# A change to a kernel

A Trainium2 kernel in raw Bass. Each change is traced through the code before it is run; then its result is given, and at the end why.

## The inputs

From the reference program:

~~~python
kernel_name = 'mk_perceiver_d2_seqx_r2_5acb4f'
~~~

The reference program's inputs, by name, type and shape:

~~~text
x: float32 [32, 32, 512]
ctx_1024: float32 [32, 257, 512]
L0_xattn_Wq: float32 [512, 512]
L0_xattn_bq: float32 [512]
L0_xattn_Wk: float32 [512, 512]
L0_xattn_bk: float32 [512]
L0_xattn_Wv: float32 [512, 512]
L0_xattn_bv: float32 [512]
L0_xattn_Wo: float32 [512, 512]
L0_xattn_bo: float32 [512]
L0_attn_Wq: float32 [512, 512]
L0_attn_Wk: float32 [512, 512]
L0_attn_Wv: float32 [512, 512]
L0_attn_gate_w: float32 [512, 512]
L0_attn_gate_b: float32 [512]
L0_attn_p_w: float32 [512, 512]
L0_attn_p_b: float32 [512]
L0_attn_out_w: float32 [512, 512]
L0_attn_out_b: float32 [512]
L0_attn_clock_w: float32 [512, 16]
L0_attn_clock_b: float32 [16]
L0_attn_ln1_g: float32 [512]
L0_attn_ln1_b: float32 [512]
L0_attn_ln2_g: float32 [512]
L0_attn_ln2_b: float32 [512]
L0_attn_mlp_w1: float32 [512, 2048]
L0_attn_mlp_b1: float32 [2048]
L0_attn_mlp_w2: float32 [2048, 512]
L0_attn_mlp_b2: float32 [512]
L0_ffn_Wg: float32 [512, 2048]
L0_ffn_bg: float32 [2048]
L0_ffn_Wu: float32 [512, 2048]
L0_ffn_bu: float32 [2048]
L0_ffn_Wd: float32 [2048, 512]
L0_ffn_bd: float32 [512]
L0_ffn_Wq: float32 [512, 512]
L0_ffn_keys: float32 [4, 64, 2, 64]
L0_ffn_down_embed: float32 [2048, 512]
L0_ffn_up_embed: float32 [2048, 512]
L1_xattn_ln_g: float32 [512]
L1_xattn_ln_b: float32 [512]
L1_xattn_Wq: float32 [512, 1024]
L1_xattn_Wkv: float32 [512, 2048]
L1_xattn_Wm: float32 [512, 1024]
L1_xattn_Wo: float32 [1024, 512]
L1_xattn_bo: float32 [512]
L1_attn_A: float32 [128]
L1_attn_Wb: float32 [512, 128]
L1_attn_bb: float32 [128]
L1_attn_Wc: float32 [128, 512]
L1_attn_bc: float32 [512]
L1_attn_Wd: float32 [512, 512]
L1_attn_bd: float32 [512]
L1_attn_Wdelta: float32 [512, 128]
L1_attn_bdelta: float32 [128]
L1_ffn_fast_b: float32 [16, 16]
L1_ffn_w_fc: float32 [2048, 512]
L1_ffn_w_proj: float32 [512, 2048]
L1_ffn_u: float32 [2048, 16]
L1_ffn_v: float32 [16, 512]
L1_ffn_gate: float32 []
~~~

## The kernel

This version passes the check below. Parts that the changes do not touch are left out, as marked.

~~~python
import numpy as np
import concourse.bass as bass
from concourse import mybir
from contextlib import ExitStack
B, L, D = 32, 32, 512
N = B * L
M = 257
KT_ = D // 128
TT = N // 128
C2 = N // 512
F = 2048
NQ = F // 512
# ... lines 13 to 17 left out
NCH, CB = N // CT, CT // L
# ... lines 19 to 23 left out
def constant_tables():
    p = np.arange(128)
    tabs = {}
    tabs["ident"] = np.eye(128)
    l = np.arange(32)
    f = np.concatenate([np.arange(17), np.arange(1, 16)])
    ang = 2 * np.pi * np.outer(l, f) / 32
    base = np.where(np.arange(32)[None, :] < 17, np.cos(ang), np.sin(ang))
    tabs["dft"] = np.kron(np.eye(4), base)
# ... lines 33 to 40 stand in the diff
        rot[i + 1, i] = 1.0
    tabs["rot"] = rot.T
    fr = np.exp(-np.arange(16, dtype=np.float32) * np.float32(np.log(10000.0) / 16))
    th = (np.arange(32, dtype=np.float32)[None, :] * fr[:, None]).astype(np.float32)
    tabs["cos"] = np.cos(th)[(p % 32) // 2]
    tabs["sin"] = np.sin(th)[(p % 32) // 2]
    tabs["causal"] = np.where(p[:, None] % 32 <= np.arange(32)[None, :], 0.0, -2.0 ** 99)
    tabs["iota"] = np.tile(np.arange(64.0), (128, 1))
    tabs["rank"] = np.tile(np.arange(8.0) - 8.0, (128, 1))
    dc = np.zeros((128, 128))
    dc[0, ::32] = 32.0
    dc[32, ::32] = 32.0
# ... lines 53 to 59 stand in the diff
    tabs["one"] = np.full((128, 1), 1.0)
    return {k: v.astype(np.float32) for k, v in tabs.items()}
TABLES = constant_tables()
TABLE_AT, at = {}, 0
for _k, _v in TABLES.items():
# ... lines 65 to 77 left out
def perceiver(nc, dram, out):
# ... lines 79 to 84 left out
    with ctx:
# ... lines 86 to 91 left out
        def tab(name, rows=128):
            a, n = TABLE_AT[name]
            return consts[0:rows, a:a + n]
# ... lines 95 to 97 left out
        XT = sb("XT", [128, 4, N])
# ... lines 99 to 103 left out
        last_raw = tab("rot").rearrange("p (k b) -> p k b", k=4)
        PIECES = 8
        with ExitStack() as until_last:
            def shared(name, shape):
                return until_last.enter_context(nc.sbuf_tensor(name, shape, f32))
            Y = shared("Y", [128, 4, N])
            XN = shared("XN", [128, 4, N])
            H = shared("H", [128, 2, 4, N])
# ... lines 112 to 118 left out
        with ExitStack() as until_last:
            def part(name, shape):
                return until_last.enter_context(nc.sbuf_tensor(name, shape, f32r))
            y_low = part("y_low", [128, 4, N])
            y_high = part("y_high", [128, 4, N])
            hid_high, hid_low = part("hid_high", [128, 4, N]), part("hid_low", [128, 4, N])
# ... lines 125 to 127 left out
            xn_high, xn_low = part("xn_high", [128, 4, N]), part("xn_low", [128, 4, N])
        with ExitStack() as until_last:
# ... lines 130 to 139 left out
            dx_high = shared_r("dx_high", [128, 4, N])
            over(1192)
            cth = shared_r("cth", [128, 4, 2, 256])
        with ExitStack() as until_last:
            over(28672 + N)
            z2_parts = until_last.enter_context(nc.sbuf_tensor("z2_parts", [128, N], f32r))
            over(9280 - 2 * N)
# ... lines 147 to 149 left out
            over(N)
            u_parts = until_last.enter_context(nc.sbuf_tensor("u_parts", [128, F], f32r))
        dx_low = y_low
        with ExitStack() as until_last:
# ... lines 154 to 157 left out
            lq_high, lk_high = rounded_part("lq_high", [128, 4, N]), rounded_part("lk_high", [128, 4, N])
            first_low = rounded_part("first_low", [128, 4, 4, 512])
            ctx_high = rounded_part("ctx_high", [128, 4, N])
            over(4608)
            lq_low, lk_low = rounded_part("lq_low", [128, 4, N]), rounded_part("lk_low", [128, 4, N])
# ... lines 163 to 189 left out
        act_bank_full, act_bank_free = sem("act_bank_full"), sem("act_bank_free")
        dve_bank_full, dve_bank_free = sem("dve_bank_full"), sem("dve_bank_free")
# ... lines 192 to 197 left out
        act_step, dve_step, pool_step = sem("act_step"), sem("dve_step"), sem("pool_step")
# ... lines 199 to 207 left out
        S = {n: sem(n) for n in (
            "b_ckln", "b_clock", "b_gsp", "b_gcs", "b_gcp", "b_pdif", "b_pexp", "b_sq", "b_rn", "b_cos",
# ... lines 210 to 287 left out
            Y[:, :, :].rearrange("p a b -> p (a b)").rearrange("p (t d) -> p t d", t=8)
        ctxT32 = Y
        VA = H[:, 0].rearrange("p a b -> p (a b)").rearrange("p (t d) -> p t d", t=8)
        bias_raw = RA["bias"][0:33]
        def first_high_of(i):
            return first_high[:, i] if i < 2 else late_high[:, i - 2]
# ... lines 294 to 300 stand in the diff
                     ("t8", (PH, 8)), ("na", (PH, 8)), ("z", (1, 4)), ("rz", (1, 4)), ("ge", (PH, 8)), ("rs", (PH, 8)),
                     ("sd", (8, 64)), ("sel", (PH, 64))])
        RT = RC
        CWQ = XN[:, 2:4].rearrange("p a b -> p (a b)").rearrange("p (k n) -> p k n", k=4)
        hid_raw = R[:, 16384:16384 + 1024].rearrange("p (i n) -> p i n", i=2)
        SJ = [H[:, 0], H[:, 1], XN]
# ... lines 307 to 310 left out
        last_rows = R[:, 9248:10272]
        RDm = region([("m256", (8, 32))], base=R[:, 14400:15592], limit=1192)
        RDa = region([("p", (4, 612)), ("kv", (2, 8, 64))], base=arena[:, 2:4, :, :].rearrange("p s a b -> p (s a b)"), limit=4096)
        XNf = XN[:, :, :].rearrange("p a b -> p (a b)")
        RDx = region([("o", (8, CT)), ("q", (2, 8, 64)), ("ptail", (1, 512)), ("aot", (2, 256))], base=XNf, limit=4096)
# ... lines 316 to 322 stand in the diff
        ct = H[:, 0, 0:2, :].rearrange("p k (b m) -> p (k b m)", b=2).rearrange("p (k b m) -> p k b m", k=4, b=2)
        ct_first = arena[:, 3, :, :].rearrange("p k (b m) -> p k b m", b=2)
        def batch_keys(bb):
            keys = kts[bb // 2 % 2].rearrange("p o i m -> p o (i m)")
            return keys[:, :, 289 * (bb % 2):289 * (bb % 2) + 289]
# ... lines 328 to 331 left out
        RE = region([("dl", (1, N)), ("bb", (1, N)), ("z", (2, N)), ("t", (2, N)), ("reset", (1, N)), ("hh", (1, N)),
                     ("wc", (1, 512))])
        RE["sh"] = R[:, 13544:13544 + N].rearrange("p (b l) -> p b l", l=L)
        RF = region([("z", (1, N)), ("z2", (1, N)), ("r", (4, 512))])
# ... lines 336 to 339 left out
        e_delta_b = H[:, 0, 2, :].rearrange("p (k n) -> p k n", k=4)
        e_d = H[:, 0, 0:2, :].rearrange("p a b -> p (a b)").rearrange("p (k n) -> p k n", k=4)
        up_raw = [H[:, 1, 0:2, :].rearrange("p a b -> p (a b)").rearrange("p (k n) -> p k n", k=4),
                  H[:, 1, 2:4, :].rearrange("p a b -> p (a b)").rearrange("p (k n) -> p k n", k=4),
# ... lines 344 to 358 left out
        LNS = [dict(src=XT, dst=XN, z=rows(RB["ot"]), double=True, plain=True, g="L0_attn_ln1_g", b="L0_attn_ln1_b"),
               dict(src=Y, dst=XN, z=R[:, 8192:12288].rearrange("p (t d) -> p t d", t=TT), double=False, plain=False,
                    g="L0_attn_ln2_g", b="L0_attn_ln2_b"),
               dict(src=XT, dst=Y, z=rows(H[:, 1]), double=False, plain=False, g=None, b=None),
# ... lines 363 to 365 left out
               dict(src=XT, dst=None, z=rows(H[:, 0]), double=False, plain=False, g=None, b=None)]
        def normed(eng, l, c):
            eng.wait_ge(act_bank_free, UA.at[("feat", l, c, 3)] + 1)
        def b1_order(j):
            return [(o, c) for c in range(C2) for o in range(4)] if j == 0 else [(o, c) for o in range(4) for c in range(C2)]
        def ch(c):
            return slice(512 * c, 512 * c + 512)
        def cs(cc):
            return slice(CT * cc, CT * cc + CT)
        def tl(t):
            return slice(128 * t, 128 * t + 128)
        block = ctx.enter_context(nc.Block())
        @block.tensor
        def _(pe):
            stage = [0]
            mm = nc.tensor.matmul
# ... lines 382 to 385 left out
            def open_act(key):
                u = UA.new(key)
                if u >= 4:
                    pe.wait_ge(act_bank_free, u - 3)
                return UA.banks[u % 4]
            def open_dve(key):
                u = UV.new(key)
                if u >= 4:
                    pe.wait_ge(dve_bank_free, u - 3)
                return UV.banks[u % 4]
            def on_act(key):
                pe.wait_ge(act_bank_free, UA.at[key] + 1)
# ... lines 398 to 405 left out
            def linear(bank, w, cols_, x, xc, more=False):
                for k in range(4):
                    last = mm(bank, w[:, k, cols_], x[:, k, xc], start=(k == 0), stop=(k == 3 and not more))
                return last
            def token_rows(l, c):
                for t in range(4 * c, 4 * c + 4):
                    b = open_dve(("lt", l, t))
                    for k in range(4):
                        last = nc.tensor.transpose(b[:, tl(k)], LNS[l]["src"][:, k, tl(t)], tab("ident"))
                    last.then_inc(dve_bank_full, 1)
            def features(l, c, key="feat"):
                on_dve(("lt", l, 4 * c + 3))
                for k in range(4):
                    b = open_act((key, l, c, k))
                    for i in range(4):
                        last = nc.tensor.transpose(b[:, tl(i)], LNS[l]["z"][:, 4 * c + i, tl(k)], tab("ident"))
                    last.then_inc(act_bank_full, 1)
            def three(bank, highs, lows, first=True, last=True):
                for k in range(4):
                    for i, (a, b_) in enumerate(((highs[0], highs[1]), (lows[0], highs[1]), (highs[0], lows[1]))):
                        done = mm(bank, a(k), b_(k), start=(first and k == 0 and i == 0), stop=(last and k == 3 and i == 2))
# ... lines 427 to 429 left out
            for t in range(TT):
                b = open_act(("ldk", t))
                for k in range(4):
                    last = mm(b[:, tl(k)], ctm[:, t, tl(k)], tab("dft"), start=True, stop=True)
                last.then_inc(act_bank_full, 1)
            for t in range(TT):
                pe.wait_ge(xn_tile, t + 1)
                b = open_dve(("ldq", t))
                for k in range(4):
                    last = mm(b[:, tl(k)], xtm[:, t, tl(k)], tab("dft"), start=True, stop=True)
# ... lines 440 to 442 left out
            for t in range(TT):
                on_dve(("ldq", t))
                for i, (name, high, low) in enumerate((("qf", lq_high, lq_low), ("kf", lk_high, lk_low))):
                    pe.wait_ge(S["a_wlo"], i + 1)
                    b = open_dve((name, t)) if i else open_act((name, t))
                    mm(b[:, :], dc_r[:, :], bias_parts[:, i, :], start=True, stop=False)
# ... lines 449 to 461 left out
            b = open_dve("corr")
            mm(b[0:32, 0:32], RA["cx"].rearrange("p a b -> p (a b)"), tab("corr"), start=True, stop=True
# ... lines 464 to 469 left out
            for c in range(C2):
                for k in range(4):
                    b = open_act(("agg", c, k))
                    for t in range(4 * c, 4 * c + 4):
                        last = mm(b[:, tl(t % 4)], VA[:, t, tl(k)], RA["mt"][:, t, :], start=True, stop=True)
                    last.then_inc(act_bank_full, 1)
            pe.wait_ge(S["a_wlo"], 4)
            for c in range(C2):
                on_act(("agg", c, 3))
                for o in range(4):
                    b = open_dve(("ao", o, c))
# ... lines 481 to 494 left out
            for c in range(C2):
# ... lines 496 to 498 left out
                for k in range(4):
                    last = mm(b[0:16, :], RB["cw"][:, k, :], XN[:, k, ch(c)], start=(k == 0), stop=(k == 3))
# ... lines 501 to 505 left out
            def clocks(o):
                pe.wait_ge(S["b_clock"], C2)
                for c in range(C2):
                    b = open_dve(("ck", o, c))
                    mm(b[:, :], tab("expand", 16)[:, tl(o)], RB["ck"][0:16, 0, ch(c)], start=True, stop=True
                       ).then_inc(dve_bank_full, 1)
            def rotations(o):
                for i, w in enumerate(("bq", "bk")):
                    for c in range(C2):
                        on_act((w, o, c))
                        b = open_dve(("r" + w, o, c))
                        mm(b[:, :], tab("rot"), H[:, 0, i, ch(c)], start=True, stop=True).then_inc(dve_bank_full, 1)
# ... lines 518 to 537 stand in the diff
                    for h in range(4):
                        hp = slice(32 * h, 32 * h + 32)
                        mm(heads[h][32 * i:32 * i + 32, 0:256].rearrange("p (x n) -> p x n", x=TT), tab("ident")[hp, hp],
                           tab("causal")[hp, :].unsqueeze(1).to_broadcast([32, TT, 32]), start=True, stop=False,
                           tile_position=(32 * h, 32 * i), skip_group_check=True)
                for tt in range(TT):
                    if tt % 4 == 0:
                        on_dve(("n", o, 1, tt // 4))
                    for i in range(4):
                        tok = slice(128 * tt + 32 * i, 128 * tt + 32 * i + 32)
                        for h in range(4):
                            hp = slice(32 * h, 32 * h + 32)
                            last = mm(heads[h][32 * i:32 * i + 32, 32 * tt:32 * tt + 32], H[hp, 0, 1, tok], H[hp, 0, 0, tok],
                                      start=False, stop=(tt == TT - 1), tile_position=(32 * h, 32 * i), skip_group_check=True)
                            if tt == TT - 1 and i == 3:
                                last.then_inc(act_bank_full, 1)
            def values(o):
                for u in range(4):
                    on_act(("s", o, 3))
                    b = open_dve(("pv", o, u))
                    for t in range(2):
                        tt = 2 * u + t
                        for h in range(4):
                            for i in range(4):
                                r = slice(32 * i, 32 * i + 32)
                                last = mm(b[r, 33 * (4 * t + h):33 * (4 * t + h) + 33], RB["p"][r, h, 32 * tt:32 * tt + 32],
                                          RB["v"][r, tt, 4 * o + h, :], start=True, stop=True, tile_position=(32 * i, 32 * i))
                    last.then_inc(dve_bank_full, 1)
            def turn(o):
                on_dve(("pv", o, 3))
                for hf in range(2):
                    b = open_act(("turn", o, hf))
                    for t in range(4):
                        last = nc.tensor.transpose(b[:, tl(t)], RB["out"][:, 4 * hf + t, :], tab("ident"))
# ... lines 572 to 578 left out
            for t in range(TT):
                b = open_act(("v", t))
                for k in range(4):
                    last = mm(b[:, :], XN[:, k, tl(t)], W("bv")[:, k, :], start=(k == 0), stop=(k == 3))
# ... lines 583 to 589 left out
            for o in range(4):
                if o < 3:
                    project(o + 1, ("bp",))
                    clocks(o + 1)
                scores(o)
                if o:
                    turn(o - 1)
                if o < 3:
# ... lines 598 to 606 stand in the diff
                free_after_act(w)
            turn(3)
            weight("bo")
            on_act(("turn", 3, 1))
            for o in range(4):
                for c in range(C2):
                    b = open_dve(("bo", o, c))
                    linear(b[:, :], W("bo"), tl(o), RB["ot"], ch(c)).then_inc(dve_bank_full, 1)
# ... lines 615 to 619 left out
            def split_linear(b, name, o, high, low, c):
                n = piece_no[(name, o)]
                pe.wait_ge(S["w_low"], n + 1)
                for k in range(4):
                    wh, wl = piece_high[:, n % PIECES, k, :], piece_low[:, n % PIECES, k, :]
                    for i, (w_, x_) in enumerate(((wh, high), (wh, low), (wl, high))):
                        last = mm(b[:, :], w_, x_[:, k, ch(c)], start=(k == 0 and i == 0), stop=(k == 3 and i == 2))
                return last
            def down(name, j, ready, first):
                for c in range(C2):
                    pe.wait_ge(ready, first + 8 * j + (4 * c + 4 if (name, j) == ("b2", 0) else 7 + c))
                    for o in range(4):
                        b = open_dve((name, j, c, o))
# ... lines 633 to 658 left out
            for t in range(TT):
                b = open_act(("sim", t))
                for j in range(4):
                    last = mm(b[:, tl(j)], H[:, 0, j, tl(t)], RC["kb"][:, j, :], start=True, stop=True)
                last.then_inc(act_bank_full, 1)
            pe.wait_ge(S["x_low"], 2 * C2)
            for j in range(NQ):
                for o in range(4):
                    for c in range(C2):
                        b = open_act(("cg", j, o, c))
                        split_linear(b, ("cg", j), o, y_high, y_low, c).then_inc(act_bank_full, 1)
                        b = open_dve(("cu", j, o, c))
# ... lines 671 to 685 left out
            def factor_rows(n):
                j, t = n // TT, n % TT
                pe.wait_ge(S["c_p"], n + 1)
                b = open_dve(("pt", j, t))
                for e in range(4):
                    last = nc.tensor.transpose(b[:, tl(e)], RC["pj"][:, t % 2, tl(e)], tab("ident"))
                last.then_inc(dve_bank_full, 1)
            def factors_out(n):
# ... lines 694 to 700 left out
                b = open_dve(("cf", j, t))
# ... lines 702 to 766 left out
            def attention_scores(bb):
                tk = slice(32 * (bb % 2), 32 * (bb % 2) + 32)
                for half in range(2):
                    two = [open_act(("sc", bb, 2 * half + par)) for par in range(2)]
# ... lines 771 to 796 left out
            def weighted(bb):
# ... lines 798 to 800 left out
                def part(lhs, rhs, first, row, stop):
                    for g in range(4):
                        for c in range(4):
                            a = 128 * (4 * (g // 2) + c) + 64 * (g % 2)
                            last = mm(b[32 * c:32 * c + 32, 64 * g:64 * g + 64], lhs[:, 128 * g + 32 * c:128 * g + 32 * c + 32],
                                      rhs[:, a:a + 64], start=(first and g == 0), stop=stop, tile_position=(row, 32 * c),
                                      skip_group_check=True)
# ... lines 808 to 927 left out
            def low_rank_mix(c):
                on_act(("z", c))
                b = open_act(("z2", c))
                mm(b[0:LR, :], FB, RF["z"][0:16, 0, ch(c)], start=True, stop=True).then_inc(act_bank_full, 1)
# ... lines 932 to 972 left out
            def step(ins):
                ins.then_inc(step_sem, 1)
                steps[0] += 1
                eng.wait_ge(step_sem, steps[0])
# ... lines 977 to 980 left out
        def _(act):
            end_stage, step = common(act, act_step)
            fn = nc.scalar.activation
            def unit(key):
                u = UA.at[key]
                act.wait_ge(act_bank_full, u + 1)
                return UA.banks[u % 4]
            def copy_out(dst, src):
                fn(dst, src, ACT.Copy).then_inc(act_bank_free, 1)
            def vrow(key):
                act.wait_ge(dve_bank_free, UV.at[key] + 1)
            def warm():
                fn(NS["warm"][:, 0, :], tab("eps"), ACT.Sqrt)
            def deviations(l, c):
# ... lines 995 to 997 left out
                if LNS[l]["plain"]:
                    fn(NS["std1"][:, 0, tiles], var, ACT.Sqrt, bias=tab("eps"))
                if LNS[l]["double"]:
                    last = fn(NS["std"][:, 0, tiles], var, ACT.Sqrt, bias=tab("eps2"), scale=1.0 + EPS)
                else:
                    last = fn(NS["std"][:, 0, tiles], var, ACT.Sqrt, bias=tab("eps"))
                last.then_inc(n_std, 1)
            def features(l, c, dst=None, key="feat"):
                spec = LNS[l]
                for k in range(4):
                    b = unit((key, l, c, k))
                    x = (spec["dst"] if dst is None else dst)[:, k, ch(c)]
                    if spec["g"] and dst is None:
                        fn(x, b[:, :], ACT.Identity, scale=col(spec["g"], k), bias=col(spec["b"], k)).then_inc(act_bank_free, 1)
# ... lines 1012 to 1025 left out
            fn(dc_r[:, :], tab("dc", 33), ACT.Copy)
# ... lines 1027 to 1030 left out
            fn(small[:, 0:8], RA["mv"][:, :, 1], ACT.Sqrt, bias=tab("eps")).then_inc(a_std, 1)
# ... lines 1032 to 1061 left out
            def gate_half(o, c):
                fn(gate_buf[o % 2][:, ch(c)], unit(("bg", o, c))[:, :], ACT.Identity, bias=col("L0_attn_gate_b", o)
                   ).then_inc(act_bank_free, 1)
            warm()
            deviations(0, 0)
            for c in range(C2):
# ... lines 1068 to 1071 left out
                fn(RB["ck"][0:16, 0, ch(c)], b[0:16, :], ACT.Identity, bias=col("clock_b", 0, 16)).then_inc(act_bank_free, 1)
                gate_half(0, c)
            act.wait_ge(act_bank_free, UA.at[("clock", C2 - 1)] + 1)
            def log1pexp(z, t, done):
                step(fn(t, z, ACT.Abs))
                step(fn(t, t, ACT.Exp, scale=-1.0))
                fn(t, t, ACT.Ln, bias=tab("one")[0:z.shape[0], :]).then_inc(done, 1)
            log1pexp(RB["ck"][0:16, 0, :], RB["t"][0:16, 0, :], S["b_ckln"])
            def gates_in(o):
                if o:
# ... lines 1082 to 1092 stand in the diff
                    fn(p_buf[o % 2][:, ch(c)], b[:, :], ACT.Identity, bias=col("L0_attn_p_b", o)).then_inc(act_bank_free, 1)
            def gates_exp(o):
                act.wait_ge(S["b_gcs"], o + 1)
                fn(gate_buf[o % 2], RB["t"][:, 1, :], ACT.Exp).then_inc(S["b_gcp"], 1)
                act.wait_ge(S["b_pdif"], o + 1)
                fn(p_buf[o % 2], p_buf[o % 2], ACT.Exp).then_inc(S["b_pexp"], 1)
            def queries_keys(o):
                for i, w in enumerate(("bq", "bk")):
                    for c in range(C2):
# ... lines 1102 to 1108 stand in the diff
            gates_in(0)
            powers_in(0)
            gates_exp(0)
            queries_keys(0)
            for t in range(TT):
                b = unit(("v", t))
                copy_out(RB["v"][:, t, :, 0:32], b[:, :].rearrange("p (h n) -> p h n", n=32))
            gates_in(1)
            for c in range(C2):
                features(0, c, Y, "plain")
# ... lines 1119 to 1129 stand in the diff
                    queries_keys(o + 1)
                if o < 2:
                    gates_in(o + 2)
            turned(3)
            end_stage()
# ... lines 1135 to 1147 left out
            for j in range(NQ):
                for i, (o, c) in enumerate(b1_order(j)):
# ... lines 1150 to 1153 left out
                    fn(hid_raw[:, n % 2], b[:, :], ACT.Gelu, bias=col("L0_attn_mlp_b1", 4 * j + o)).then_inc(act_bank_free, 1)
                    act.wait_ge(act_bank_free, UA.at[("b1", j, o, c)] + 1)
# ... lines 1156 to 1167 left out
            for c in range(C2):
# ... lines 1169 to 1171 left out
                for o in range(4):
                    copy_out(H[:, 0, o, ch(c)], unit(("cq", o, c))[:, :])
# ... lines 1174 to 1197 left out
            for j in range(NQ):
                for o in range(4):
                    for c in range(C2):
# ... lines 1201 to 1204 left out
                        fn(RC["s"][:, u % 4, :], b[:, :], ACT.Silu, bias=col("L0_ffn_bg", 4 * j + o)
                           ).then_inc(act_bank_free, 1)
# ... lines 1207 to 1221 left out
            def hidden(j, t):
                b = unit(("ce", j, t))
                fn(SJ[j % 3][:, t % 4, ch(t // 4)], b[:, :], ACT.Silu).then_inc(act_bank_free, 1)
# ... lines 1225 to 1264 left out
            def exponentials(bb):
                for g in range(4):
# ... lines 1267 to 1273 left out
                    fn(RDa["p"][:, g, 320 * (bb % 2):320 * (bb % 2) + 289], b[:, 0:289], ACT.Exp, bias=small[:, 16 + x:17 + x], scale=HD1 ** -0.5,
                       accum_out=small[:, 24 + x:25 + x]).then_inc(act_bank_free, 1)
# ... lines 1276 to 1331 left out
            fn(small[:, 34:35], small[:, 33:34], ACT.Ln, bias=tab("one")).then_inc(S["e_a"], 1)
            warm()
            deviations(4, 0)
            for c in range(C2):
# ... lines 1336 to 1339 left out
                fn(RE["z"][:, 0, ch(c)], b[:, :], ACT.Identity, bias=col("L1_attn_bdelta")).then_inc(act_bank_free, 1)
            act.wait_ge(act_bank_free, UA.at[("dl", C2 - 1)] + 1)
# ... lines 1342 to 1367 left out
            act.wait_ge(act_bank_free, UA.at[("z2", 0)] + 1)
            copy_out(RF["z"][0:16, 0, ch(1)], unit(("z", 1))[0:16, :])
            low_rank_mix(1)
            act.wait_ge(act_bank_free, UA.at[("z2", 1)] + 1)
            def f_up(j, c):
                if j:
                    act.wait_ge(dve_bank_full, UV.at[("fp", j - 1, c, 3)] + 1)
                for o in range(4):
# ... lines 1376 to 1379 left out
                    fn(RF["r"][:, n % 4, :], b[:, :], ACT.Relu, scale=SCALE["s"][:, 0, 4 * j + o:4 * j + o + 1]
                       ).then_inc(act_bank_free, 1)
                    act.wait_ge(act_bank_free, UA.at[("ff", j, c, o)] + 1)
# ... lines 1383 to 1396 left out
        def _(dve):
            end_stage, step = common(dve, dve_step)
            v = nc.vector
            def unit(key):
                u = UV.at[key]
                dve.wait_ge(dve_bank_full, u + 1)
                return UV.banks[u % 4]
            def on_act(key):
                dve.wait_ge(act_bank_free, UA.at[key] + 1)
# ... lines 1406 to 1431 left out
            def add_to_stream(key, o, c, bias=None):
                b = unit(key)
                x = XT[:, o, ch(c)]
                if bias is None:
                    v.tensor_tensor(x, b[:, :], x, ALU.add).then_inc(dve_bank_free, 1)
                else:
                    v.scalar_tensor_tensor(x, b[:, :], bias, x, ALU.add, ALU.add).then_inc(dve_bank_free, 1)
# ... lines 1439 to 1454 left out
            for t in range(TT):
                dve.wait_ge(S["a_khi"], t + 1)
                b = UA.banks[UA.at[("ldk", t)] % 4]
                v.tensor_tensor(lk_low[:, :, tl(t)], b[:, :].rearrange("p (k n) -> p k n", k=4), lk_high[:, :, tl(t)].bitcast(f32),
                                ALU.subtract).then_inc(act_bank_free, 1)
# ... lines 1460 to 1467 left out
            step(v.reciprocal(small[:, 0:8], small[:, 0:8]))
# ... lines 1469 to 1481 left out
            for t in range(TT):
                on_act(("qf", t))
                b = unit(("kf", t))
                v.tensor_tensor_reduce(out=RA["qs"][:, t % 2, :], in0=RA["qs"][:, t % 2, :], in1=b[:, :], scale=1.0, scalar=0.0,
                                       op0=ALU.mult, op1=ALU.add, accum_out=RA["C"][:, 0, t:t + 1]).then_inc(dve_bank_free, 1)
# ... lines 1487 to 1494 left out
            v.tensor_tensor(RA["cx"], RA["C"][:, 0, :].unsqueeze(2).to_broadcast([128, 8, 4]),
                            tab("own_batch").unsqueeze(1).to_broadcast([128, 8, 4]), ALU.mult).then_inc(cx_ready, 1)
# ... lines 1497 to 1505 left out
            step(v.reciprocal(small[0:32, 9:10], small[0:32, 9:10]))
            step(v.tensor_scalar(e8[:, 0:TOPK], e8[:, 0:TOPK], small[0:32, 9:10], None, ALU.mult))
            eq = RA["eq"][0:32, :, :]
            step(v.tensor_tensor(eq, tab("iota", 32)[:, 0:32].unsqueeze(1).to_broadcast([32, TOPK, 32]),
                                 fi8[:, 0:TOPK].unsqueeze(2).to_broadcast([32, TOPK, 32]), ALU.is_equal))
            step(v.tensor_tensor(eq, eq, e8[:, 0:TOPK].unsqueeze(2).to_broadcast([32, TOPK, 32]), ALU.mult))
            step(v.tensor_reduce(RA["w2"][0:32, 0, :], eq.rearrange("p k t -> p t k"), AX.X, ALU.add))
# ... lines 1513 to 1515 left out
            for c in range(C2):
                for k in range(4):
                    dve.wait_ge(S["a_ahi"], 4 * c + k + 1)
                    b = UA.banks[UA.at[("agg", c, k)] % 4]
                    v.scalar_tensor_tensor(lk_low[:, k, ch(c)], b[:, :], col("L0_xattn_bv", k), lk_high[:, k, ch(c)].bitcast(f32),
                                           ALU.add, ALU.subtract).then_inc(act_bank_free, 1)
# ... lines 1522 to 1527 left out
            reset = RB["reset"]
            v.memset(RB["v"][:, :, :, 32:33], 1.0)
# ... lines 1530 to 1536 left out
            for c in range(C2):
                v.scalar_tensor_tensor(RB["ck"][0:16, 0, ch(c)], RB["ck"][0:16, 0, ch(c)], 0.0, RB["t"][0:16, 0, ch(c)],
                                       ALU.max, ALU.add).then_inc(S["b_clock"], 1)
            pcs, q, k = H[:, 1, 2, :], H[:, 0, 0, :], H[:, 0, 1, :]
            t0, t1 = RB["t"][:, 0, :], RB["t"][:, 1, :]
            byb = dict(l=L)
            rg = RB["rg"][:, 0, :]
# ... lines 1544 to 1550 stand in the diff
                pv3 = p.rearrange("p (b l) -> p b l", **byb)
# ... lines 1552 to 1560 stand in the diff
                    v.tensor_tensor(p[:, ch(c)], b[:, :], p[:, ch(c)], ALU.mult).then_inc(dve_bank_free, 1)
# ... lines 1562 to 1570 stand in the diff
                        b = unit(("r" + w, o, c))
                        v.tensor_tensor(t_[:, ch(c)].rearrange("p (b l) -> p b l", **byb),
                                        b[:, :].rearrange("p (b l) -> p b l", **byb),
                                        tab("sin").unsqueeze(1).to_broadcast([128, 16, L]), ALU.mult).then_inc(dve_bank_free, 1)
                stored(("rbk", o, C2 - 1))
# ... lines 1576 to 1582 stand in the diff
                step(v.tensor_scalar(norms, norms, 1e-12, None, ALU.max))
                v.reciprocal(norms, norms).then_inc(S["b_rn"], 1)
            def spread_norm(o):
                for c in range(C2):
                    for i, x in enumerate((q, k)):
                        b = unit(("n", o, i, c))
                        v.tensor_tensor(x[:, ch(c)], b[:, :], x[:, ch(c)], ALU.mult).then_inc(dve_bank_free, 1)
            def normalise(o):
                for u in range(4):
                    b = unit(("pv", o, u))[:, 0:264].rearrange("p (x n) -> p x n", n=33)
                    den = small[:, 48 + 8 * (u % 2):56 + 8 * (u % 2)]
                    step(v.reciprocal(den, b[:, :, 32]))
                    v.tensor_tensor(RB["out"][:, 2 * u:2 * u + 2, :].rearrange("p t (h n) -> p (t h) n", n=32), b[:, :, 0:32],
# ... lines 1596 to 1608 left out
            for o in range(4):
                for c in range(C2):
                    b = unit(("bo", o, c))
                    v.scalar_tensor_tensor(Y[:, o, ch(c)], b[:, :], col("L0_attn_out_b", o), Y[:, o, ch(c)], ALU.add, ALU.add
# ... lines 1613 to 1626 left out
            step(v.tensor_tensor(XT[:, :, 0:512], XT[:, :, 0:512], Y[:, :, 0:512], ALU.add))
            for n in range(2, 4):
                split_low(n)
            for j in range(NQ):
                for i, (o, c) in enumerate(b1_order(j)):
# ... lines 1632 to 1635 left out
                    if n == 0:
                        inputs_low(1)
                        step(v.tensor_tensor(XT[:, :, 512:1024], XT[:, :, 512:1024], Y[:, :, 512:1024], ALU.add))
# ... lines 1639 to 1649 left out
            v.tensor_copy(iota8, tab("iota").unsqueeze(2).to_broadcast([128, 64, 8]))
            step(v.tensor_copy(rank8[:, 0, :], tab("rank")))
# ... lines 1652 to 1661 left out
            def route_pairs(t):
                v.tensor_copy(keys8, RT["ti"].bitcast(u32))
                step(v.tensor_tensor(RT["cand"].rearrange("p h (a b) -> p h a b", a=8),
                                     RT["tv"][:, 0:4, :].unsqueeze(3).to_broadcast([128, PH, 8, 8]),
                                     RT["tv"][:, 4:8, :].unsqueeze(2).to_broadcast([128, PH, 8, 8]), ALU.add))
# ... lines 1667 to 1672 left out
            def route_chosen(t):
# ... lines 1674 to 1678 left out
                v.tensor_reduce(RT["na"].rearrange("p h a -> p (h a)"), sel.rearrange("p h (a b) -> p (h a) b", a=8), AX.X, ALU.add)
                step(v.tensor_scalar(RT["ge"], keys8[:, 0:4, :], 32.0, None, ALU.is_ge))
            def added(e):
                for m in (4, 2):
                    step(v.tensor_tensor(e[:, :, 0:m], e[:, :, 0:m], e[:, :, m:2 * m], ALU.add))
# ... lines 1684 to 1747 left out
            for j in range(NQ):
                for o in range(4):
                    for c in range(C2):
# ... lines 1751 to 1753 left out
                        v.scalar_tensor_tensor(RC["s"][:, u % 4, :], b[:, :], col("L0_ffn_bu", 4 * j + o), RC["s"][:, u % 4, :],
                                               ALU.add, ALU.mult).then_inc(dve_bank_free, 1)
# ... lines 1756 to 1815 left out
            def values(bb):
                for blk in range(2):
                    for half in range(2):
                        b = unit(("vt", bb, blk, half))
                        v.tensor_copy(RD["vt"][:, 2 * (bb % 2) + blk, 512 * half:512 * half + 512], b[:, :]).then_inc(dve_bank_free, 1)
# ... lines 1821 to 1891 left out
            v.reciprocal(rs, sc).then_inc(S["f_rs"], 1)
            end_stage()
            def rounded(n, row, after=None):
# ... lines 1895 to 1899 left out
                v.tensor_scalar(w, w, 1.5 * 2.0 ** 23, -1.5 * 2.0 ** 23, ALU.add, ALU.add).then_inc(S["f_round"], 1)
# ... lines 1901 to 1950 left out
            def inputs_low(c):
                if c:
                    on_act(("z", 0))
                for k in range(4):
                    dve.wait_ge(S["f_yhi"], 4 * c + k + 1)
                    b = UA.banks[UA.at[("feat", 5, c, k)] % 4]
                    v.tensor_tensor(Yl[:, k, ch(c)], b[:, :], Yh[:, k, ch(c)].bitcast(f32), ALU.subtract).then_inc(act_bank_free, 1)
# ... lines 1958 to 1963 left out
            def low_rank():
                for c in range(C2):
                    dve.wait_ge(S["f_zhi"], c + 1)
                    v.scalar_tensor_tensor(Z2[32:48, ch(c)], UA.banks[UA.at[("z2", c)] % 4][32:48, :],
                                           cols[32:48, COLUMN_AT["gate"]:COLUMN_AT["gate"] + 1], Z2[32:48, ch(c)].bitcast(f32),
                                           ALU.mult, ALU.subtract).then_inc(act_bank_free, 1)
# ... lines 1970 to 1994 left out
        def _(pool):
# ... lines 1996 to 2000 left out
            for o in range(4):
                for i, w in enumerate(("bq", "bk")):
                    pool.wait_ge(act_bank_free, UA.at[(w, o, C2 - 1)] + 1)
                    pool.wait_ge(dve_bank_full, UV.at[("r" + w, o, C2 - 1)] + 1)
                    x3 = H[:, 0, i, :].rearrange("p (b l) -> p b l", l=L)
                    g.tensor_tensor(x3, x3, tab("cos").unsqueeze(1).to_broadcast([128, B, L]), ALU.mult).then_inc(S["b_cos"], 1)
# ... lines 2007 to 2019 left out
            pool.wait_ge(act_bank_free, UA.at["m256"] + 1)
# ... lines 2021 to 2042 left out
        def _(sp):
            slot_last = {}
            def load(i):
                name, s_, src = loads[i]
                if s_ in slot_last:
                    sem_, val = released[slot_last[s_]]
# ... lines 2049 to 2052 left out
                sp.dma_start(dst, src).then_inc(slot_full[s_], 16)
# ... lines 2054 to 2084 left out
            sp.dma_start(RB["cw"], dram["L0_attn_clock_w"].rearrange("(k p) n -> p k n", p=128)).then_inc(in_small, 16)
# ... lines 2086 to 2099 left out
            two = dram["ctxT"].rearrange("(k p) (b m) -> p k b m", p=128, m=M)
            def load_ct(pr, dst):
                for i in range(2):
                    sp.dma_start(dst[:, :, i, :], two[:, :, 2 * pr + i, 0:256]).then_inc(S["d_ct"], 16)
# ... lines 2104 to 2123 left out
            for g_, name in enumerate(GROUPS):
                load(at_ + g_)
                w, half = name
                sp.wait_ge(act_bank_free, UA.at[(w, half, 3, C2 - 1)] + 1)
# ... lines 2128 to 2222 left out
def kernel(**inputs):
# ... lines 2224 to 2228 left out
    dram = {k: nc.dram_tensor(f"in_{k}", v.shape, f32, kind="ExternalInput").ap() for k, v in arrays.items()}
    dram["scratch"] = nc.dram_tensor("scratch", (32, 2048), f32).ap()
    dram["spill"] = nc.dram_tensor("spill", (len(GROUPS), PAIRS, 128, 256), f32).ap()
# ... lines 2232 to 2235 left out
~~~

## The check

Each version is built for the chip and then run in the instruction-level simulator with its race detector on. The run must end, and the outputs must be finite and agree with the reference within bounds. A version can fail by a data race, a semaphore race, a deadlock, NaN or inf, wrong values, a read of memory that it has not written, or a refusal by the build. The simulator fills memory that was never written with NaN and refuses most reads of bytes that still belong to an earlier tile. The race detector takes semaphore waits and drains, with what follows from them, as order. Queue order serves between TensorE's matmuls and transposes, except in the row-tile case below; on another engine it does not order a compute instruction's write after an earlier compute instruction's read, whatever the distance. It also counts as data races, when nothing orders them, two engines on one PSUM bank and 32-partition quadrant, reads included; two matmuls from different row tiles of one tiling mode into one bank and quadrant; and two Pool instructions in which different Q7 cores both read or both write the same 16 partitions, the cores being counted from each operand's start partition. A wait on an engine's compute instruction covers its earlier compute instructions. Most reads of SBUF or PSUM bytes last written under another tensor's name are refused, padding included.

## Change 1, to the kernel above

~~~diff
--- before.py
+++ after.py
@@ -33,8 +33,7 @@
     wf = np.where((f == 0) | (f == 16), 1.0, 2.0)
     tabs["corr"] = np.tile((base * wf[None, :]).T / (32 * 512), (4, 1))
     tabs["own_batch"] = (p[:, None] // 32 == np.arange(4)[None, :]) * 1.0
-    tabs["head_sum"] = (p[:, None] // 32 == np.arange(32)[None, :]) * 1.0
-    tabs["head_spread"] = (p[:, None] % 32 == p[None, :] // 32) * 1.0
+    tabs["head_sum"] = (p[:, None] // 32 == np.arange(44)[None, :] - 12) * 1.0
     rot = np.zeros((128, 128))
     for i in range(0, 128, 2):
         rot[i, i + 1] = -1.0
@@ -53,7 +52,7 @@
     tabs["dc"] = dc
     ex = np.zeros((128, 512))
     for c in range(512):
-        ex[c // 32, c] = 1.0
+        ex[c // 32::32, c] = 1.0
     tabs["expand"] = ex
     tabs["eps"] = np.full((128, 1), EPS)
     tabs["eps2"] = np.full((128, 1), EPS * EPS)
@@ -294,7 +293,7 @@
         NS = region([("st", (TT, 6)), ("mv", (TT, 2)), ("std", (1, TT)), ("std1", (1, TT)), ("ratio", (1, TT)), ("warm", (1, 1))],
                     base=moments, limit=96)
         RB = region([("v", (8, 16, 33)), ("ot", (4, N)), ("reset", (1, N)), ("ck", (1, N)), ("p", (4, 256)), ("p2", (1, N)),
-                     ("out", (8, 128)), ("rg", (1, N)), ("cw", (4, 16)), ("t", (2, N)), ("pm", (1, 32))])
+                     ("out", (8, 128)), ("rg", (1, N)), ("cw", (4, 16)), ("t", (2, N)), ("pm", (1, 32)), ("lg", (1, N))])
         RC = region([("sim", (8, 512)), ("kb", (4, 128)), ("Tx", (8, PH, 32)), ("Ex", (8, PH, 32)), ("Ry", (8, PH, 64)),
                      ("Ey", (8, PH, 64)), ("eq", (1, 2048)), ("s", (4, 512)), ("xv", (1, 8)),
                      ("pj", (2, 512)), ("tv", (8, 8)), ("ti", (8, 8)), ("cand", (PH, 64)), ("rep", (PH, 64)),
@@ -316,7 +315,7 @@
         OUT1 = RDx["o"]
         stage_out = [R[:, 5152:5152 + 4096].rearrange("p (b o t) -> p b o t", b=PAIRS, o=4),
                      XNf.rearrange("p (b o t) -> p b o t", b=PAIRS, o=4)]
-        norms = H[:, 0, 2, 0:512]
+        norms = H[:, 0, 2, 0:128]
         gate_buf, p_buf = [H[:, 1, 0, :], H[:, 1, 3, :]], [H[:, 1, 1, :], RB["p2"][:, 0, :]]
         EE = [RC["sim"][:, 0:4].rearrange("p t n -> p (t n)"), RC["sim"][:, 4:8].rearrange("p t n -> p (t n)"),
               RC["s"].rearrange("p t n -> p (t n)")]
@@ -518,20 +517,24 @@
             def norm_sums(o):
                 pe.wait_ge(S["b_sq"], 4 * (o + 1))
                 b = open_act(("n", o))
-                for i in range(2):
-                    for c in range(C2):
-                        j = 32 * (2 * i + c)
-                        last = mm(b[j:j + 32, :], tab("head_sum"), H[:, 0, 2 + i, ch(c)], start=True, stop=True,
-                                  tile_position=(0, j))
+                for s_ in range(4):
+                    for i in range(2):
+                        for c in range(C2):
+                            j = 32 * (2 * i + c)
+                            last = mm(b[j:j + 32, 0:128], tab("head_sum")[:, 12 - 4 * s_:44 - 4 * s_], H[:, 0, 2 + i, tl(4 * c + s_)],
+                                      start=(s_ == 0), stop=(s_ == 3), tile_position=(0, j), skip_group_check=True)
                 last.then_inc(act_bank_full, 1)
             def norm_spread(o):
                 pe.wait_ge(S["b_rn"], o + 1)
                 for c in range(C2):
-                    for i in range(2):
-                        j = 32 * (2 * i + c)
-                        b = open_dve(("n", o, i, c))
-                        mm(b[:, :], tab("head_spread")[j:j + 32, :], norms[j:j + 32, :], start=True, stop=True,
-                           tile_position=(j, 0)).then_inc(dve_bank_full, 1)
+                    two = [open_dve(("n", o, i, c)) for i in range(2)]
+                    for s_ in range(4):
+                        for i in range(2):
+                            j = 32 * (2 * i + c)
+                            last = mm(two[i][:, tl(s_)], tab("expand")[j:j + 32, tl(s_)], norms[j:j + 32, :], start=True, stop=True,
+                                      tile_position=(j, 0))
+                            if s_ == 3:
+                                last.then_inc(dve_bank_full, 1)
             def scores(o):
                 heads = [open_act(("s", o, h)) for h in range(4)]
                 for i in range(4):
@@ -598,9 +601,9 @@
                     project(o + 1, ("bq", "bk"))
                     rotations(o + 1)
                     norm_sums(o + 1)
-                values(o)
                 if o < 2:
                     project(o + 2, ("bg",))
+                values(o)
                 if o < 3:
                     norm_spread(o + 1)
             for w in ("bq", "bk", "bg", "bp"):
@@ -1082,11 +1085,9 @@
                     for c in range(C2):
                         gate_half(o, c)
                 act.wait_ge(act_bank_free, UA.at[("bg", o, C2 - 1)] + 1)
-                if o == 0:
-                    act.wait_ge(S["b_clock"], C2)
-                else:
-                    act.wait_ge(S["b_rn"], o)
-                log1pexp(gate_buf[o % 2], RB["t"][:, 0, :], S["b_gsp"])
+                if o:
+                    act.wait_ge(S["b_gcs"], o)
+                log1pexp(gate_buf[o % 2], RB["lg"][:, 0, :], S["b_gsp"])
             def powers_in(o):
                 for c in range(C2):
                     b = unit(("bp", o, c))
@@ -1102,7 +1103,7 @@
                         b = unit((w, o, c))
                         fn(H[:, 0, 2 + i, ch(c)], b[:, :], ACT.Square).then_inc(S["b_sq"], 1)
                         copy_out(H[:, 0, i, ch(c)], b[:, :])
-                fn(norms, unit(("n", o))[:, :], ACT.Sqrt).then_inc(act_bank_free, 1)
+                fn(norms, unit(("n", o))[:, 0:128], ACT.Sqrt).then_inc(act_bank_free, 1)
             def turned(o):
                 for hf in range(2):
                     copy_out(RB["ot"][:, o, ch(hf)], unit(("turn", o, hf))[:, :])
@@ -1119,11 +1120,10 @@
             for o in range(4):
                 if o < 3:
                     powers_in(o + 1)
+                    gates_exp(o + 1)
                 for h in range(4):
                     b = unit(("s", o, h))
                     fn(RB["p"][:, h, :], b[:, 0:256], ACT.Exp, scale=32 ** -0.5).then_inc(act_bank_free, 1)
-                if o < 3:
-                    gates_exp(o + 1)
                 if o:
                     turned(o - 1)
                 if o < 3:
@@ -1544,7 +1544,7 @@
             def gates(o):
                 g, p = gate_buf[o % 2], p_buf[o % 2]
                 dve.wait_ge(S["b_gsp"], o + 1)
-                step(v.scalar_tensor_tensor(t0, g, 0.0, t0, ALU.max, ALU.add))
+                step(v.scalar_tensor_tensor(t0, g, 0.0, RB["lg"][:, 0, :], ALU.max, ALU.add))
                 step(v.tensor_tensor_scan(t1, reset[:, 0, :], t0, 0.0, ALU.mult, ALU.subtract))
                 v.tensor_scalar(t1, t1, -60.0, 50.0, ALU.max, ALU.min).then_inc(S["b_gcs"], 1)
                 on_act(("bp", o, C2 - 1))
@@ -1552,9 +1552,6 @@
                 step(v.tensor_reduce(RB["pm"][:, 0, :], pv3, AX.X, ALU.max))
                 v.tensor_tensor(pv3, pv3, RB["pm"][:, 0, :].unsqueeze(2).to_broadcast([128, B, L]), ALU.subtract
                                 ).then_inc(S["b_pdif"], 1)
-                dve.wait_ge(S["b_gcp"], o + 1)
-                step(v.tensor_scalar(rg, g, 1e-8, None, ALU.add))
-                step(v.reciprocal(rg, rg))
                 dve.wait_ge(S["b_pexp"], o + 1)
                 for c in range(C2):
                     b = unit(("ck", o, c))
@@ -1562,9 +1559,14 @@
                 stored(("ck", o, C2 - 1))
                 step(v.tensor_tensor_scan(pcs, reset[:, 0, :], p, 0.0, ALU.mult, ALU.add))
                 step(v.tensor_scalar(pcs, pcs, 1e-8, None, ALU.add))
-                step(v.reciprocal(pcs, pcs))
-                v.tensor_tensor(pcs, g, pcs, ALU.mult)
-                step(v.tensor_tensor(p, p, rg, ALU.mult))
+                dve.wait_ge(S["b_gcp"], o + 1)
+                step(v.scalar_tensor_tensor(rg, g, 1e-8, pcs, ALU.add, ALU.mult))
+                step(v.reciprocal(rg, rg))
+                step(v.tensor_tensor(pcs, pcs, rg, ALU.mult))
+                step(v.scalar_tensor_tensor(rg, g, 1e-8, rg, ALU.add, ALU.mult))
+                v.tensor_tensor(p, p, pcs, ALU.mult)
+                dve.wait_ge(S["b_gcp"], o + 1)
+                step(v.tensor_tensor(rg, g, rg, ALU.mult))
             def rotate(o):
                 for w, t_ in (("bq", t0), ("bk", t1)):
                     for c in range(C2):
@@ -1576,7 +1578,7 @@
                 dve.wait_ge(S["b_cos"], 2 * (o + 1))
                 v.tensor_tensor(q, q, t0, ALU.add)
                 step(v.tensor_tensor(k, k, t1, ALU.add))
-                v.tensor_tensor(q, q, pcs, ALU.mult)
+                v.tensor_tensor(q, q, rg, ALU.mult)
                 step(v.tensor_tensor(k, k, p_buf[o % 2], ALU.mult))
             def norm(o):
                 on_act(("n", o))
~~~

### Trace

1. Hunks in order.
 - Tables: `head_sum` becomes [128,44], `head_spread` goes, and `expand` repeats its rows every 32 partitions.
 - `RB` gains `lg` (1024 floats). `norms` shrinks to `H[:, 0, 2, 0:128]`.
 - PE: `norm_sums` accumulates four slices into 128 columns, and `norm_spread` opens two DVE banks and writes four slices to each. `values(o)` moves behind `project(o + 2, ("bg",))`.
 - ACT: `gates_in` drops its `b_clock` and `b_rn` waits, waits on `b_gcs` for o > 0, and writes `lg`. Sqrt reads 128 columns. `gates_exp(o + 1)` moves ahead of the score exponentials.
 - DVE: `gates` reads `lg`, writes `t0`, and uses one reciprocal. `rotate` scales q by `rg`.

2. `norm_sums` indices. `tab("head_sum")[:, 12 - 4 * s_:44 - 4 * s_]` is one at output column m where p//32 = m - 4s.
 - For s=0, heads land on rows j+0..3. For s=1 they land on j+4..7, and for s=3 on j+12..15, reading columns 0..31 of the table.
 - The moving operand is `tl(4 * c + s_)`, so c=1, s=3 reads tokens 896..1023.
 - Each quadrant j starts at s=0 and adds three times. The PSUM page of the Trainium skill has `first_mm` clear the bank only in the quadrants written, so opening quadrant 32 leaves quadrant 0's bits set.
 - All four use row position 0, so no two row tiles share the bank.
 - Rows j+16..31 receive zeros.

3. `norm_spread` indices. `ex[c // 32::32, c] = 1.0` sets row r where r % 32 = c//32. With `tab("expand")[j:j + 32, tl(s_)]`, output row m picks norm row 4s + m//32, which matches step 2.
 - Unused norm rows hold max(0, 1e-12), reciprocal 1e12, multiplied by zero and therefore finite.
 - `clocks` reads rows 0..15, where c//32 ≤ 15 leaves the old values.
 - Is a bank shared by row tiles? For c=0, i=0 uses row 0 in `two[0]` and i=1 uses row 64 in `two[1]`: different banks. Each bank's four columns come from one row tile, and `open_dve` waits for the bank's earlier use to be freed.
 - Increments come at s=3 in order i=0, i=1, matching units `("n", o, 0, c)` then `("n", o, 1, c)`.

4. `norms` overwrites the first 128 columns of the q squares. ACT writes it behind `unit(("n", o))`, whose increment sits on the last matmul, so all PE reads are over.

5. Gate arithmetic, with G = g+1e-8 and P = cumsum+1e-8. `rg` is GP, then 1/(GP); `pcs` is 1/G; `rg` is 1/P; `p` is p/G; `rg` is g/P. The old factors were g/P for q and p/G for k, so they agree. G and P are at least about 1e-8, so 1/(GP) stays near 1e16 at most. The unstepped `v.tensor_tensor(p, p, pcs, ALU.mult)` is followed by a step on the same engine, which covers it.

6. Could the moved `gates_exp(o + 1)` block ACT? At o=0 it waits for `b_gcs` ≥ 2 and `b_pdif` ≥ 2, from `gates(1)`. That needs `b_gsp` ≥ 2, from `gates_in(1)` before the loop, and `("bp", 1, ...)`, drained by `powers_in(1)` just ahead. The PE opens ck(1) and the rotations before pv(0), so DVE bank order puts `gates(1)` ahead of `normalise(0)`. The DVE call list itself is left out, but the bank order shows no cycle.

7. ACT unit order against PE: bp, s, turn, bq/bk, n, bg on both sides. Moving `values` changes neither list, since pv uses DVE banks and still precedes `norm_spread`. `gates_in(o+2)` waits for `b_gcs` ≥ o+2, given by `gates(o+1)`, which `gates_exp(o+1)` already needed.

8. `lg` reuse: ACT writes `lg` for o=1 behind `act.wait_ge(S["b_gcs"], o)`. The DVE read of `lg` precedes that increment behind a step, so this closes. `gate_buf[o % 2]` is refilled after the `("s", o, h)` units. Those imply `on_dve(("n", o, 1, tt // 4))`, hence the end of `gates(o)` and `rotate(o)`.

9. The removed `act.wait_ge(S["b_clock"], C2)`: what did it protect? The clock softplus writes `RB["t"][0:16, 0, :]` on ACT. DVE then reads it twice:
 `v.scalar_tensor_tensor(RB["ck"][0:16, 0, ch(c)], ..., RB["t"][0:16, 0, ch(c)], ALU.max, ALU.add).then_inc(S["b_clock"], 1)`
 for c=0 and c=1, with no step. `t0` is `RB["t"][:, 0, :]`, the same bytes on partitions 0..15.
 - Before, ACT waited for `b_clock` = 2, then wrote t0 and raised `b_gsp`. DVE's wait on `b_gsp` ≥ 1 therefore carried the completion of its own two reads.
 - Now ACT raises `b_gsp` after writing `lg`, with no knowledge of `b_clock`. DVE waits for `b_gsp` ≥ 1 and issues `step(v.scalar_tensor_tensor(t0, g, 0.0, RB["lg"][:, 0, :], ALU.max, ALU.add))`, writing t0.
 - So this is a write after an earlier read on DVE. The check states that queue order does not order it, at any distance.

10. Does another printed wait close step 9? The `step` inside `gates(0)` waits after the t0 write, not before. ACT's path to `b_gsp` holds waits on bg and its own steps only, and neither follows from `b_clock`. PE waits for `b_clock` in `clocks(0)`, but DVE takes `("ck", 0, c)` later inside `gates`, past the write. Between the clock loop and `def gates` the printed lines are assignments without instructions. Lines 1596 to 1608, where `gates(0)` is called, are left out, so a wait there is not visible. For o ≥ 1, t0's previous readers are covered by the steps in `rotate`; the defect is in the first trip.

11. Space: `RB` sums to 16608 floats before and 17632 after. `RC` sums to 17424, so the region holds at least that. The limit of `R` and the total are left out, so this stays open; the tables shrink by 116 columns.

12. Weighing: indices, arithmetic, bank use and bank order hold. The fault met first is the unordered DVE write of `t0` in `gates(0)` over the clock reads of `RB["t"][0:16, 0]`, exposed by dropping the `b_clock` wait. It exists on every schedule unless a hidden wait stands before `gates(0)`. The forecast is a data race, with a smaller doubt about the unseen space limit.

Verdict before the run: it fails with a data race (chance of passing: 22 in 100).

### Result

The version failed with a data race.

~~~text
RaceCondition: Single-core race (core 0)
WRITE(R) without proper synchronization with prior op READ(R) which is DVE instruction #135, but this WRITE is only synchronized with DVE instructions through #126.
Prior Instruction I-16497 : DVE TensorScalarPtr wait:S[b_ckln]>=1 out=[dt.float32@R_set+9344:[[18048, 16], [1, 512]]] in=[dt.float32@R_set+9344:[[18048, 16], [1, 512]], 0, dt.float32@R_set+14528:[[18048, 16], [1, 512]]] op0=AluOpType.max reverse0=False op1=AluOpType.add reverse1=False apply_transpose=False is_tensor_scalar_addr=False is_scalar_tensor_tensor=True is_tensor_tensor_scan=False negate_second_output=False  update:S[b_clock]++1
Current Instruction I-16500 : DVE TensorScalarPtr wait:S[b_gsp]>=1 out=[dt.float32@R_set+14528:[[18048, 128], [1, 1024]]] in=[dt.float32@H_set+4096:[[8192, 128], [1, 1024]], 0, dt.float32@R_set+16608:[[18048, 128], [1, 1024]]] op0=AluOpType.max reverse0=False op1=AluOpType.add reverse1=False apply_transpose=False is_tensor_scalar_addr=False is_scalar_tensor_tensor=True is_tensor_tensor_scan=False negate_second_output=False  update:S[dve_step]++1
~~~

## Trying a fix

Step 9 found it. I-16500 writes `t0` at R_set+14528 after waiting only for `b_gsp`; I-16497 is a clock read of those bytes on 16 partitions and raises `b_clock`. DVE must wait for both clock increments before `gates(0)`.

~~~diff
--- before.py
+++ after.py
@@ -1538,4 +1538,5 @@
                 v.scalar_tensor_tensor(RB["ck"][0:16, 0, ch(c)], RB["ck"][0:16, 0, ch(c)], 0.0, RB["t"][0:16, 0, ch(c)],
                                        ALU.max, ALU.add).then_inc(S["b_clock"], 1)
+            dve.wait_ge(S["b_clock"], C2)
             pcs, q, k = H[:, 1, 2, :], H[:, 0, 0, :], H[:, 0, 1, :]
             t0, t1 = RB["t"][:, 0, :], RB["t"][:, 1, :]
~~~

The loop raises `b_clock` exactly C2 = 2 times, so the new wait can always end, and it orders both reads before the first `t0` write. Later writes of `t0` in `gates` follow the steps in `rotate`. ACT keeps its separate `lg` buffer and needs no restored wait. No space or bank count changes. The remaining risk is a second fault, hidden so far, in the moved bank order or in left-out lines. Chance of passing: 86 in 100.

The patched version passed the check.

The run confirms that the added wait cures the fault and leaves no second one for the check; the patched version was not run on a chip. The cause says "DVE must wait for both clock increments before `gates(0)`", but a wait inside `gates`, just before the `t0` write, or ACT's old wait before `log1pexp` would order the pair too.

## Why change 1 failed

The stated check decides: outside TensorE, queue order does not order a compute instruction's write after an earlier compute instruction's read. Before the change, ACT waited for both clock increments before `log1pexp`, so its `b_gsp` carried completion of the DVE reads back to DVE. The page "VectorE: DVE Perf Modes" of the Trainium skill reports stale same-engine reads after writes; this is a write after a read, so harm on a chip is unclear.

The trace in hindsight. The forecast was right, and step 9 decided it. Step 10 left open a possible wait in the left-out lines where `gates(0)` is called; the message settles that none ordered the pair, and the patched version adds one right after the clock loop. Step 11 left the space open; its sum of 17632 floats for `RB` agrees with the message, where `lg` starts at 16608 and the row of `R_set` is 18048 floats. Step 6 rested partly on a DVE call list that is left out; the patched version, which keeps that order, settles that nothing deadlocks in the simulator.

To carry over. When a buffer is moved and another engine's wait is dropped with it, check whether that wait also carried completion of the first engine's own earlier reads to a later write. On any engine but TensorE, under this check, queue order does not order such a write when the read and the write are compute instructions; a wait or a drain that covers those reads does, and the wait may be on its own engine, or on another engine whose later signal it waits for.
